# Re-placing the per-step feed-forward and row-sum uses in the four-bank PSUM ring, with the `ffn1` bank for the last two transposes of the quantised integers

A Trainium2 kernel in raw Bass, reviewed for correctness before it was run.

## The reference

~~~python
import numpy as np
import jax
import jax.numpy as jnp
def _softmax(x, axis=-1):
    return jax.nn.softmax(x, axis=axis)
def _gelu(x):
    return jax.nn.gelu(x, approximate=True)
def _silu(x):
    return jax.nn.silu(x)
def _sigmoid(x):
    return jax.nn.sigmoid(x)
def _layernorm(x, axis=-1, eps=1e-05):
    m = jnp.mean(x, axis=axis, keepdims=True)
    v = jnp.var(x, axis=axis, keepdims=True)
    return (x - m) / jnp.sqrt(v + eps)
def _scatter_add(tgt, idx, src, axis=0):
    return tgt.at[idx].add(src)
def _segment_sum(src, seg, n):
    return jax.ops.segment_sum(src, seg, n)
kernel_name = 'mk_adaln_ffn_d1_seqx_r2_d1fd78'
def setup_inputs(seed: int=0):
    np.random.seed(seed)
    _w = jnp.asarray
    def _rec_inputs():
        import jax
        import jax.numpy as jnp
        _rk = jax.random.key(seed)
        x = 7.22e-05 + 1 * jax.random.normal(jax.random.fold_in(_rk, 1), (8, 512, 1024), jnp.float32)
        _lenS = 512 - jax.random.randint(jax.random.fold_in(_rk, 7), (8,), 0, max(1, 512 // 4) + 1, jnp.int32)
        _lenS2 = 512 - jax.random.randint(jax.random.fold_in(_rk, 8), (8,), 0, max(1, 512 // 4) + 1, jnp.int32)
        cond_2048 = jax.random.bernoulli(jax.random.fold_in(_rk, 11), 0.8975, (8, 1024)).astype(jnp.float32)
        return (x, cond_2048)
    x, cond_2048 = _rec_inputs()
    def _L0_cond_setup():
        import jax, jax.numpy as jnp
        import numpy as np
        import math
        D_MODEL = 512
        NUM_HEAD = 16
        NEG_INF = -1e+30
        key = jax.random.key(seed)
        k_x, k_m, k_q, k_k, k_v = jax.random.split(key, 5)
        B, C, T = (4, D_MODEL, 1024)
        x = jax.random.normal(k_x, (B, C, T), dtype=jnp.float32)
        mask = (jax.random.uniform(k_m, (B, T)) < 0.9).astype(jnp.float32)
        limit = math.sqrt(6.0 / (C + C))
        Wq = jax.random.uniform(k_q, (C, C), minval=-limit, maxval=limit, dtype=jnp.float32)
        Wk = jax.random.uniform(k_k, (C, C), minval=-limit, maxval=limit, dtype=jnp.float32)
        Wv = jax.random.uniform(k_v, (C, C), minval=-limit, maxval=limit, dtype=jnp.float32)
        b = jnp.zeros((1,), dtype=jnp.float32)
        return {'x': x, 'mask': mask, 'Wq': Wq, 'Wk': Wk, 'Wv': Wv, 'b': b}
    _L0_cond_all = _L0_cond_setup()
    _L0_cond_in = {k: v for k, v in _L0_cond_all.items() if k in ('Wq', 'Wk', 'Wv', 'b')}
    del _L0_cond_all
    def _L0_ffn_setup():
        import jax, jax.numpy as jnp
        import numpy as np
        EPS = 1e-07
        def per_token_quant_int8(x, eps=EPS):
            absmax = jnp.max(jnp.abs(x), axis=-1, keepdims=True)
            scale = jnp.maximum(absmax, eps) / 127.0
            q = jnp.clip(jnp.round(x / scale), -128, 127).astype(jnp.int8)
            return (q, scale)
        key = jax.random.key(seed)
        k1, k2, k3, k4 = jax.random.split(key, 4)
        B, S, IN, OUT = (4, 2048, 1024, 1024)
        x = jax.random.normal(k1, (B, S, IN), dtype=jnp.float32)
        weight = jax.random.randint(k2, (OUT, IN), -127, 128, dtype=jnp.int32).astype(jnp.int8)
        w_scale = jax.random.uniform(k3, (OUT, 1), dtype=jnp.float32) * 0.01 + 0.0001
        bias = jax.random.normal(k4, (OUT,), dtype=jnp.float32)
        return {'x': x, 'weight': weight, 'w_scale': w_scale, 'bias': bias}
    _L0_ffn_all = _L0_ffn_setup()
    _L0_ffn_in = {k: v for k, v in _L0_ffn_all.items() if k in ('weight', 'w_scale', 'bias')}
    del _L0_ffn_all
    return {'x': x, 'cond_2048': cond_2048, 'L0_cond_Wq': _L0_cond_in['Wq'], 'L0_cond_Wk': _L0_cond_in['Wk'], 'L0_cond_Wv': _L0_cond_in['Wv'], 'L0_cond_b': _L0_cond_in['b'], 'L0_ffn_weight': _L0_ffn_in['weight'], 'L0_ffn_w_scale': _L0_ffn_in['w_scale'], 'L0_ffn_bias': _L0_ffn_in['bias']}
def reference(x, cond_2048, L0_cond_Wq, L0_cond_Wk, L0_cond_Wv, L0_cond_b, L0_ffn_weight, L0_ffn_w_scale, L0_ffn_bias):
    import jax
    import jax.numpy as jnp
    def _L0_cond_ref(x, mask, Wq, Wk, Wv, b):
        import jax, jax.numpy as jnp
        import numpy as np
        import math
        D_MODEL = 512
        NUM_HEAD = 16
        NEG_INF = -1e+30
        B, C, T = x.shape
        H = NUM_HEAD
        Dh = C // H
        def proj(W):
            y = jnp.einsum('oc,bct->bto', W, x)
            return y.reshape(B, T, H, Dh).transpose(0, 2, 1, 3)
        Q, K, V = (proj(Wq), proj(Wk), proj(Wv))
        att = jnp.einsum('bhqd,bhkd->bhqk', Q, K) * (1.0 / math.sqrt(Dh))
        att = att + b[0]
        m = mask[:, None, None, :]
        att = att * m + (1.0 - m) * NEG_INF
        att = jax.nn.softmax(att, axis=-1)
        y = jnp.einsum('bhqk,bhkd->bhqd', att, V)
        y = y.transpose(0, 2, 1, 3).reshape(B, T, C)
        return y.transpose(0, 2, 1)
    def _L0_ffn_ref(x, weight, w_scale, bias):
        import jax, jax.numpy as jnp
        import numpy as np
        EPS = 1e-07
        def per_token_quant_int8(x, eps=EPS):
            absmax = jnp.max(jnp.abs(x), axis=-1, keepdims=True)
            scale = jnp.maximum(absmax, eps) / 127.0
            q = jnp.clip(jnp.round(x / scale), -128, 127).astype(jnp.int8)
            return (q, scale)
        q, in_scale = per_token_quant_int8(x)
        acc = jnp.einsum('bsk,nk->bsn', q, weight, preferred_element_type=jnp.int32)
        out = acc.astype(jnp.float32) * in_scale * w_scale[:, 0] + bias
        return out.astype(jnp.float16)
    x = x + _L0_ffn_ref(_L0_cond_ref(x, cond_2048, L0_cond_Wq, L0_cond_Wk, L0_cond_Wv, L0_cond_b), L0_ffn_weight, L0_ffn_w_scale, L0_ffn_bias)
    return x
_drawn_inputs = setup_inputs
def setup_inputs(seed=0):
    import zlib
    import numpy as np
    out = dict(_drawn_inputs(seed))
    spreads = {}
    factors = {}
    for name, (base, spread) in spreads.items():
        noise = np.random.default_rng([zlib.crc32(name.encode()), seed]).standard_normal(out[name].shape)
        drawn = base * np.exp(spread * noise) if base else spread * noise
        out[name] = jnp.asarray(drawn.astype(out[name].dtype))
    for name, factor in factors.items():
        out[name] = (out[name] * factor).astype(out[name].dtype)
    return out
~~~

## The kernel before

This version passed the check below.

Parts that the change does not touch are left out, as marked.

~~~python
from contextlib import ExitStack
import concourse.bass as bass
from concourse import mybir
ALU = mybir.AluOpType
ACT = mybir.ActivationFunctionType
AX_X = mybir.AxisListType.X
F32 = mybir.dt.float32
F32R = mybir.dt.float32r
BF16 = mybir.dt.bfloat16
F16 = mybir.dt.float16
I8 = mybir.dt.int8
I32 = mybir.dt.int32
P = 128
B, C, T = 8, 512, 1024
H, DH = 16, 32
GH = P // DH
G = H // GH
STEPS = B * G
CT = C // P
TT = T // P
N = 512
QH = T // N
NEG = -1e30
LIFT = 2.0 ** 33
EPS = 1e-07
MAGIC = 1.5 * 2.0 ** 23
ROW_BIAS = 3 * DH
ROW_MAX = ROW_BIAS + 2
ROWS = ROW_MAX + 2
UNITS = QH * TT * GH
PAIRS = GH * TT
CHUNK = PAIRS // 2
LOADS_K, LOADS_Q = 16 * 5, 16 * 3
LOADED_Q, LOADED_K = (0, 2), (0, 1)
RING = 8
PAIRS_OF_TILES = ((0, 1), (2, 3), (4, 5), (6, 7))
PAIRED = ((0, 2, 3), (0, 1, 2))
FIRST = 1
ADDED = ((2, 3, 5, 7), (6, 3, 5, 7))
ADDS = len(ADDED[0])
FREED = [{FIRST: 1, **{tile: k + 1 for k, tile in enumerate(added)}} for added in ADDED]
LAST = STEPS - 1
OWN = 20
EARLY = (UNITS - OWN) // 2
HALVES = 2 * PAIRS
BURST = 2 * GH
RINGS = 4
WARM_FIRST, WARM_LAST = 8, 20
TURN_1, SUMS_1, TURN_0, TURN_Q, SUMS_0 = 20, 27, 52, 55, 59
FFN, SKEW = SUMS_0, SUMS_1
EXTRAS = {TURN_1: ("turn",), SUMS_1: ("sums",), TURN_0: ("turn",), TURN_Q: ("turn_q",),
          SUMS_0: ("unused", "sums", "ffn0", "ffn1")}
USES = [(kind, t) for t in range(UNITS) for kind in ("max",) + EXTRAS.get(t, ())]
PLACE = {use: i for i, use in enumerate(USES)}
assert len(USES) % RINGS == 0
ROUND, INTS = 43, 51
SCORES = 3
MAX_ROWS = 16
GROUPS = 3 * TT
STAGES = 2 * CT
PROJECTED = GROUPS * B
def wait(eng, sem, value):
    if not isinstance(value, int) or value > 0:
        eng.wait_ge(sem, value)
def score_bank(s, t):
    if isinstance(s, int) and s == LAST and t > SKEW:
        return (t - SKEW - 1 + SCORES) % (SCORES + 1)
    return (t - (t > SKEW)) % SCORES
def score_before(s, t):
    earlier = [(i - UNITS, score_bank(None, i)) for i in range(UNITS)] + [(i, score_bank(s, i)) for i in range(t)]
    used = [i for i, bank in earlier if bank == score_bank(s, t)]
    return used[-1] if used else None
def max_of_slot(s, t):
    return (s + 1, (t - OWN) // 2) if t >= OWN else (s, (t + UNITS - OWN) // 2)
def has_max(t, ahead):
    return ahead or t < OWN
def load_q(eng, qk_d, q_stack, s, par, half, k, loaded):
    part = (0, 0, 1)[k]
    rows = qk_d[part][bass.ds(s * P, P), half * N:(half + 1) * N].rearrange("(h r) t -> r h t", h=GH)
    eng.dma_start(q_stack[par][k * DH:(k + 1) * DH, half, :, :].bitcast(F32), rows).then_inc(loaded[par], 16)
# ... lines 81 to 87 left out
def landed(all_parts, n):
    return all_parts + (all_parts - 16) * (n - 1)
def set_rows(nc, q_stack, k_stack, stack_set):
    nc.gpsimd.memset(k_stack[ROW_BIAS:ROWS, :, :].bitcast(F32), 1.0).then_inc(stack_set, 1)
# ... lines 92 to 119 left out
def project(nc, x, mask, wqT, wkT, wvT, qk_d, v_d, bias_d, cond_b, fw, wT, ws_rep, fb_rep, w_scale, f_bias,
# ... lines 121 to 124 left out
    QHI, QLO, KHI, KLO = range(4)
    with ExitStack() as ctx:
        sb = lambda name, shape, dt: ctx.enter_context(nc.sbuf_tensor(name, shape, dt))
        sem = lambda name: sems.enter_context(nc.semaphore(name))
# ... lines 129 to 170 left out
        V_BANKS = tuple((bank + SCORES - TT) % SCORES for bank in range(SCORES))
        TURN_BANK = banks[7]
        TURN_AFTER = CHUNK + 2
        TURN_STORE = TURN_AFTER * 4 // (3 * CT)
# ... lines 175 to 245 left out
        def _(pe):
            def product(par, kind, i, k, bank):
                a, term = divmod(k, 3)
                wp, xp = ((w_hi, x_hi), (w_hi, x_lo), (w_lo, x_hi))[term]
                if kind < 2:
                    g, th = divmod(i, 2)
                    lhsT = wp[:, kind, a, g * P:(g + 1) * P]
                    rhs = xp[par][:, a, th * N:(th + 1) * N]
                else:
                    lhsT = xp[par][:, a, i * P:(i + 1) * P]
                    rhs = wp[:, kind, a, :]
                return pe.matmul(bank[:, :], lhsT, rhs, start=(k == 0), stop=(k == 3 * CT - 1))
            def batch(b, par, last=False):
                first = isinstance(b, int) and b == 0
                if first:
                    for a in range(CT):
# ... lines 262 to 267 left out
                        for i in range(TT):
                            for k in (3 * a + 1, 3 * a + 2):
                                mm = product(par, 0, i, k, banks[i])
                            if a == CT - 1:
                                mm.then_inc(proj_done, 1)
                for n in range(TT if first else 0, GROUPS - TT if last else GROUPS):
                    kind, i = divmod(n, TT)
                    if first and i == 0:
# ... lines 276 to 282 left out
                    elif kind == 1:
                        pe.wait_ge(q_lo_done, TT * b + i + 1)
                    else:
                        pe.wait_ge(k_scaled_done, TT * b + i + 1)
                    for k in range(3 * CT):
                        mm = product(par, kind, i, k, banks[i])
                    mm.then_inc(proj_done, 1)
                if last:
# ... lines 291 to 293 left out
                    for i in range(TT):
                        if i < len(V_BANKS):
                            pe.wait_ge(k_scaled_done, TT * b + V_BANKS[i] + 1)
                        else:
                            pe.wait_ge(v_done, TT * b + i - len(V_BANKS) + 1)
                        for k in range(3 * CT):
# ... lines 300 to 326 left out
        def _(act):
# ... lines 328 to 344 left out
            def batch(b, par, last=False):
                for n in range(GROUPS):
# ... lines 347 to 356 left out
                    elif kind == 1:
                        act.wait_ge(k_scaled_done, TT * b + i + 1)
                        nc.scalar.activation(part_hi[:, slot, half], k_scaled[:, i % 2, :], ACT.Copy).then_inc(k_hi_done, 1)
                    else:
                        act.wait_ge(proj_done, GROUPS * b + n + 1)
                        wait(act, v_stored[i % 2], 16 * (b * TT // 2 + i // 2))
                        bank = banks[V_BANKS[i % len(V_BANKS)] if last else i]
                        nc.scalar.activation(v_out[:, i % 2, :], bank[:, :], ACT.Copy).then_inc(v_done, 1)
                        if last and i == TURN_STORE - 1:
# ... lines 366 to 381 left out
        def _(dve):
# ... lines 383 to 394 left out
            def batch(b, par):
# ... lines 396 to 403 left out
                for i in range(TT):
                    th = i % 2
                    if i == 0:
                        dve.wait_ge(mask_loaded[par], 16 * (b // 2 + 1) if isinstance(b, int) else 8 * (b - par) + 16)
                    dve.wait_ge(proj_done, GROUPS * b + TT + i + 1)
                    wait(dve, k_lo_done, TT * b + i - 1)
# ... lines 410 to 445 left out
        def _(pool):
# ... lines 447 to 455 left out
            def batch(b, par, last=False):
                if last:
# ... lines 458 to 460 left out
                    pool.wait_ge(stack_set, 2)
                else:
                    split_x(b + 1, 1 - par)
                for i in range(TT):
# ... lines 465 to 476 left out
def attend(nc, x, qk_d, v_d, bias_d, fw, ws_rep, fb_rep, out,
# ... lines 478 to 481 left out
    with ExitStack() as ctx:
        sb = lambda name, shape, dt: ctx.enter_context(nc.sbuf_tensor(name, shape, dt))
        sem = lambda name: sems.enter_context(nc.semaphore(name))
# ... lines 485 to 491 left out
        q_int = sb("q_int", [P, T], BF16)
        qT = sb("qT", [P, TT, P], BF16)
        absmax = sb("absmax", [P, 2], F32)
        floor = sb("floor", [P, 1], F32)
# ... lines 496 to 502 left out
        score = banks[0:SCORES]
        score = score + [ring[PLACE["unused", SUMS_0] % RINGS]]
        pv = banks[7]
        res = v_out[:, :, :].rearrange("p a c -> p (a c)")
# ... lines 507 to 516 left out
        ffn_done = sem("ffn_done")
        exp_done = sem("exp_done")
        y_raw_done = sem("y_raw_done")
        sums_out = sem("sums_out")
        qT_out = sem("qT_out")
        recip_done = sem("recip_done")
        factor_done = sem("factor_done")
        y_done = sem("y_done")
        absmax_done = sem("absmax_done")
        floor_done = sem("floor_done")
        scale_done = sem("scale_done")
        inv_done = sem("inv_done")
        rounded = sem("rounded")
        q_done = sem("q_done")
        prod_done = sem("prod_done")
        acc_done = sem("acc_done")
        pair_begun = sem("pair_begun")
        pair_done = [sem(f"pair_done{i}") for i in range(len(PAIRS_OF_TILES))]
        half_done = sem("half_done")
        last_rounded = sem("last_rounded")
        last_q_done = sem("last_q_done")
        last_half_done = sem("last_half_done")
        last_res_done = sem("last_res_done")
        res_done = sem("res_done")
        def halves_before(s, half):
            return QH * s + half
        def pairs_before(s, half, i):
            return s * sum(i in paired for paired in PAIRED) + half * (i in PAIRED[0])
        def ring_of(use):
            return ring[PLACE[use] % RINGS]
        def all_steps(eng, body):
            body(0, 0, prev=False)
            body(1, 1)
            body(2, 0)
            with eng.Fori(1, STEPS // 2 - 2) as pair:
                body(2 * pair + 1, 1)
                body(2 * pair + 2, 0)
            body(STEPS - 3, 1)
            body(STEPS - 2, 0)
            body(STEPS - 1, 1, ahead=False)
        def uses(s, par):
            return (s - par) // 2 + 1
        @block.sync
        def _(sp):
            def store_out(s, half):
                sp.wait_ge(res_done, 2 * s + half + 1)
                sp.dma_start(out[bass.ds(s * P, P), half * N:(half + 1) * N],
                             res[:, half * N:(half + 1) * N]).then_inc(out_stored, 16)
            def step(s, par, prev=True, ahead=True):
                first = isinstance(s, int) and s == 0
                second = not isinstance(s, int) or s >= 2
                if ahead and not first:
                    sp.wait_ge(score_done, UNITS * s)
                    for part in range(2):
                        load_bias(sp, bias_d, k_stack, s + 1, 1 - par, part, k_loaded)
                    for k in LOADED_K:
                        load_k(sp, qk_d, k_stack, s + 1, 1 - par, k, k_loaded)
# ... lines 574 to 576 left out
                store_max(sp, q_stack, max_parts, par, 1, max_rows)
                if ahead:
                    for k in (0, 1, 2) if first else LOADED_Q:
                        load_q(sp, qk_d, q_stack, s + 1, 1 - par, 1, k, q2_loaded)
                    if first:
# ... lines 582 to 585 left out
                if not isinstance(s, int) or s + 2 < STEPS:
                    sp.wait_ge(score_done, UNITS * s + UNITS // 2)
                    for k in LOADED_Q:
                        load_q(sp, qk_d, q_stack, s + 2, par, 0, k, q1_loaded)
                if ahead:
                    sp.wait_ge(max_lo_done, 2 * s + 3)
                    store_max(sp, q_stack, max_parts, 1 - par, 0, max_rows)
            sp.wait_ge(proj_done, PROJECTED)
            for k in range(3):
                load_q(sp, qk_d, q_stack, 1, 1, 0, k, q1_loaded)
            for k in range(3):
                load_k(sp, qk_d, k_stack, 1, 1, k, k_loaded)
            sp.wait_ge(stack_set, 3)
            for part in range(2):
                load_bias(sp, bias_d, k_stack, 1, 1, part, k_loaded)
            all_steps(sp, step)
            store_out(LAST - 1, 0)
            store_out(LAST - 1, 1)
            sp.wait_ge(out_stored, 32 * LAST)
            sp.dma_start(res[:, :], x[LAST * P:STEPS * P, :]).then_inc(res_loaded, 16)
            store_out(LAST, 0)
            sp.wait_ge(last_res_done, 1)
            sp.dma_start(out[LAST * P:STEPS * P, N:2 * N], res[:, N:2 * N]).then_inc(out_stored, 16)
            sp.wait_ge(out_stored, 32 * STEPS)
        @block.tensor
        def _(pe):
            def taken(s, use):
                kind, t = use
                if kind == "unused":
                    return False
                if not isinstance(s, int):
                    return True
                if kind == "max":
                    return 0 <= max_of_slot(s, t)[0] < STEPS
                if use == ("turn", TURN_0):
                    return 0 <= s < LAST
                if use in (("turn", TURN_1), ("sums", SUMS_0)):
                    return 0 <= s < STEPS
                return 0 <= s - 1 < STEPS
            def wait_ring(s, use):
                kind, t = use
                if kind == "max":
                    own, pair = max_of_slot(s, t)
                    pe.wait_ge(neg_max_done, HALVES * own + 2 * pair + t % 2 + 1)
                elif kind == "sums":
                    pe.wait_ge(sums_out, 2 * s + (t == SUMS_0))
                elif kind == "turn":
                    pe.wait_ge(max_lo_done, 2 * s + (2 if t == TURN_1 else 3))
                elif kind == "turn_q":
                    pe.wait_ge(qT_out, s)
                else:
                    pe.wait_ge(prod_done, 2 * s - (kind == "ffn0"))
            def take_ring(s, use):
                if isinstance(s, int) and s == 0 and PLACE[use] < RINGS:
                    pe.wait_ge(neg_max_done, 2 * EARLY)
                else:
                    back, i = s, PLACE[use] - RINGS
                    while True:
                        if i < 0:
                            back, i = back - 1, i + len(USES)
                        if taken(back, USES[i]):
                            break
                        i -= RINGS
                    wait_ring(back, USES[i])
                return ring_of(use)
            def scores(s, par, t):
                half, kt, h = t // (TT * GH), t // GH % TT, t % GH
# ... lines 653 to 656 left out
                if score_before(s, t) is None:
                    pe.wait_ge(neg_max_done, HALVES * STEPS)
                else:
                    wait(pe, exp_done, UNITS * s + score_before(s, t) + 1)
                pe.matmul(score[score_bank(s, t)][:, :], k_stack[par][0:ROWS, h, kt * P:(kt + 1) * P],
                          q_stack[par][0:ROWS, half, h, :], start=True, stop=True).then_inc(score_done, 1)
            def next_max(s, par, t):
                own, pair = max_of_slot(s, t)
                stack = 1 - par if t >= OWN else par
                if t % 2 == 0:
                    if isinstance(own, int) and (own, pair) == (1, 0):
# ... lines 668 to 676 left out
                    if pair in (CHUNK, CHUNK + 2 * GH):
                        wait(pe, q2_doubled, 2 * (own - 2) + (pair - CHUNK) // (2 * GH) + 1)
                row_max(pe, take_ring(s, ("max", t)), q_stack, k_stack, stack, pair, t % 2, rowmax_done)
            def weigh(s, par, kt):
                half = kt // TT
# ... lines 682 to 685 left out
                    wait(pe, y_raw_done, 2 * s + half)
                for h in range(GH):
                    mm = pe.matmul(pv[h * DH:(h + 1) * DH, :], v_in[:, par, kt % TT, h * DH:(h + 1) * DH],
                                   probs[:, kt % RING, h, :], start=(kt % TT == 0), stop=(kt % TT == TT - 1))
                mm.then_inc(pv_done, 1)
            def sum_rows(s, half, buf):
                if isinstance(s, int) and (s, half) == (0, 0):
                    pe.wait_ge(const_set, 3)
                pe.wait_ge(acc_done, ADDS * halves_before(s, half) + ADDS)
                for h in range(GH):
                    mm = pe.matmul(buf[h * DH:(h + 1) * DH, 0:N], ones[:, :], acc[:, half, h, :], start=True, stop=True)
                mm.then_inc(sum_done, 1)
            def sum_tile(tile, buf, start=False, stop=False):
                if tile == PAIRS_OF_TILES[0][1]:
                    pe.wait_ge(pair_done[0], 16 * QH * STEPS)
                else:
                    pe.wait_ge(exp_done, UNITS * LAST + GH * (TT + tile + 1))
                for h in range(GH):
                    mm = pe.matmul(buf[h * DH:(h + 1) * DH, 0:N], ones[:, :], probs[:, tile, h, :], start=start, stop=stop)
                if stop:
                    mm.then_inc(sum_done, 1)
            def turn_q(s):
                if isinstance(s, int) and s == 0:
                    pe.wait_ge(ident16_set, 1)
                    pe.wait_ge(fw_done, 1)
                pe.wait_ge(q_done, s + 1)
                if isinstance(s, int) and s == LAST:
                    pe.wait_ge(last_q_done, 1)
                buf16 = take_ring(s + 1, ("turn_q", TURN_Q))[:, :].bitcast(BF16)
                for tt in range(TT):
                    tr = pe.transpose(buf16[:, tt * P:(tt + 1) * P], q_int[:, tt * P:(tt + 1) * P], ident16[:, :])
                tr.then_inc(qT_done, 1)
            def ffn(s):
                pe.wait_ge(qT_out, s + 1)
                for half in range(2):
                    buf = take_ring(s + 1, (f"ffn{half}", FFN))
                    cols = slice(half * N, (half + 1) * N)
                    for tt in range(TT):
                        mm = pe.matmul(buf[:, :], qT[:, tt, :], fw[:, tt, cols], start=(tt == 0), stop=(tt == TT - 1))
                    mm.then_inc(ffn_done, 1)
            def step(s, par, prev=True, ahead=True):
                for t in range(UNITS):
                    scores(s, par, t)
                    if has_max(t, ahead):
                        next_max(s, par, t)
                    if t == GH - 1 and prev:
                        for kt in (QH * TT - 2, QH * TT - 1):
                            weigh(s - 1, 1 - par, kt)
                    if t % BURST == GH - 1 and t > GH:
                        for kt in (t // GH - 2, t // GH - 1):
                            weigh(s, par, kt)
                    if t == TURN_1:
                        turn_max(pe, take_ring(s, ("turn", t)), neg_max, ident, s, 1, joined, maxT_done)
                    if t == SUMS_1 and prev:
                        sum_rows(s - 1, 1, take_ring(s, ("sums", t)))
                    if t == TURN_0 and ahead:
                        turn_max(pe, take_ring(s, ("turn", t)), neg_max, ident, s + 1, 0, joined, maxT_done)
                    if t == TURN_Q and prev:
                        turn_q(s - 1)
                    if t == SUMS_0 and ahead:
                        sum_rows(s, 0, take_ring(s, ("sums", t)))
                    if not ahead and t == UNITS - 13:
                        last_sums = take_ring(s, ("sums", SUMS_0))
                        sum_tile(2, last_sums, start=True)
                    if not ahead and t == UNITS - 5:
                        for tile in (3, 4, 5):
                            sum_tile(tile, last_sums)
                    if t == FFN and prev:
                        ffn(s - 1)
                    if not ahead and t == UNITS - 1:
                        pe.wait_ge(prod_done, 2 * LAST - 1)
                        sum_rows(s, 0, ring_of(("ffn0", FFN)))
                        for kt in (QH * TT - 2, QH * TT - 1):
                            weigh(s, par, kt)
                        for tile in (6, 7, 1):
                            sum_tile(tile, last_sums, stop=tile == 1)
                        for i in range(WARM_LAST):
                            pe.matmul(score[0][:, :], k_stack[par][0:ROWS, 0, 0:P], q_stack[par][0:ROWS, 1, 0, :], start=True, stop=True)
            for s in range(STEPS):
                step(s, s % 2, prev=s > 0, ahead=s < LAST)
            turn_q(LAST)
            ffn(LAST)
        @block.scalar
        def _(act):
            def exps(s, t):
                half, kt, h = t // (TT * GH), t // GH % TT, t % GH
                if h == 0:
                    wait(act, pv_done, QH * TT * s + t // GH - RING + 1)
                    before = halves_before(s, half) - 1
                    if kt in FREED[1 - half]:
                        wait(act, acc_done, ADDS * before + FREED[1 - half][kt])
                    else:
                        wait(act, pair_done[kt // 2], 16 * pairs_before(s, half, kt // 2))
                act.wait_ge(score_done, UNITS * s + t + 1)
                nc.scalar.activation(probs[:, kt, h, :], score[score_bank(s, t)][:, :], ACT.Exp).then_inc(exp_done, 1)
            def take_y(s, half):
                act.wait_ge(pv_done, QH * TT * s + (half + 1) * TT)
                wait(act, y_done, 2 * (s - 1) + half + 1)
# ... lines 784 to 808 left out
            def double_q2(s, i):
                act.wait_ge(q2_loaded[s % 2], landed(LOADS_Q, uses(s, s % 2)))
                nc.scalar.activation(q_stack[s % 2][DH:2 * DH, 1, 2 * i:2 * i + 2, :],
                                     q_stack[s % 2][0:DH, 1, 2 * i:2 * i + 2, :].bitcast(F32), ACT.Copy).then_inc(q2_doubled, 1)
            def step(s, prev=True, ahead=True):
                for t in range(UNITS):
                    exps(s, t)
                    if prev and ahead and t == 19:
                        double_k(s + 1, 0)
                    if prev and ahead and t == 27:
                        for h in range(1, GH):
                            double_k(s + 1, h)
                    if prev and ahead and t == 35:
                        double_q2(s + 1, 0)
                    if t == GH - 1 and prev:
                        take_y(s - 1, 1)
                    if t == TURN_1:
                        high_max(nc, act, ring_of(("turn", t)), max_parts, marks, s, 1, maxT_done, max_rows, max_hi_done)
                    if t == UNITS // 2 + GH - 1:
                        take_y(s, 0)
                    if prev and ahead and t == SUMS_0:
                        double_q2(s + 1, 1)
                    if s + 2 < STEPS and t == SUMS_0:
                        double_q1(s + 2)
                    if t == ROUND and prev:
                        round_rows(s - 1)
                    if t == INTS and prev:
                        make_ints(s - 1)
                        if s >= 2:
                            store_out(s - 2, 1)
                    if t == SUMS_0 and prev:
                        load_res(s - 1)
                    if t == TURN_0 and ahead:
                        high_max(nc, act, ring_of(("turn", t)), max_parts, marks, s + 1, 0, maxT_done, max_rows, max_hi_done)
            for i in range(2):
                act.wait_ge(part_stored[i], 16 * B * STAGES)
            for s in range(STEPS):
                step(s, prev=s > 0, ahead=s < LAST)
            round_rows(LAST, slice(0, N))
            make_ints(LAST, slice(0, N))
        @block.vector
        def _(dve):
# ... lines 851 to 855 left out
            nc.vector.memset(magic[:, 1:2], -MAGIC).then_inc(const_set, 1)
            def recip(s, half, buf):
                dve.wait_ge(sum_done, 2 * s + half + 1)
                wait(dve, recip_done, 2 * s + half)
# ... lines 860 to 875 left out
            def scales(s):
                dve.wait_ge(absmax_done, 2 * s + 2)
                dve.wait_ge(floor_done, s + 1)
                wait(dve, prod_done, 2 * s)
                nc.vector.tensor_scalar(scale[:, :], absmax[:, 1:2], floor[:, 0:1], 1.0 / 127.0, ALU.max, ALU.mult).then_inc(scale_done, 1)
                dve.wait_ge(scale_done, s + 1)
                nc.vector.reciprocal(inv_scale[:, :], scale[:, :]).then_inc(inv_done, 1)
            def normalise_last():
                dve.wait_ge(factor_done, 2 * STEPS)
                dve.wait_ge(pv_done, QH * TT * STEPS)
                dve.wait_ge(q_done, LAST)
                nc.vector.tensor_tensor(y[:, N:2 * N], pv[:, :], factor[:, 1, :], ALU.mult).then_inc(y_done, 1)
            def round_last():
                dve.wait_ge(inv_done, STEPS)
                nc.vector.tensor_scalar(y[:, N:2 * N], y[:, N:2 * N], inv_scale[:, 0:1], MAGIC, ALU.mult, ALU.add).then_inc(last_rounded, 1)
                dve.wait_ge(last_rounded, 1)
                dve.wait_ge(qT_done, LAST)
                nc.vector.tensor_scalar(q_int[:, N:2 * N], y[:, N:2 * N], -MAGIC, None, ALU.add).then_inc(last_q_done, 1)
            def finish_last():
                dve.wait_ge(prod_done, 2 * STEPS)
                dve.wait_ge(res_done, 2 * LAST)
                nc.vector.tensor_tensor(half16[:, 1, :], prod[:, 1, :], fb_rep[:, N:2 * N], ALU.add).then_inc(last_half_done, 1)
                dve.wait_ge(last_half_done, 1)
                dve.wait_ge(res_loaded, 16 * STEPS)
                nc.vector.tensor_tensor(res[:, N:2 * N], res[:, N:2 * N], half16[:, 1, :], ALU.add).then_inc(last_res_done, 1)
            def take_qT(s):
                dve.wait_ge(qT_done, s + 1)
                wait(dve, ffn_done, 2 * s)
                nc.vector.tensor_copy(qT[:, :, :].rearrange("p a b -> p (a b)"), ring_of(("turn_q", TURN_Q))[:, :].bitcast(BF16)[:, 0:T]).then_inc(qT_out, 1)
            def scale_product(s, half):
                dve.wait_ge(ffn_done, 2 * s + half + 1)
                wait(dve, half_done, 2 * (s - 1) + half + 1)
                nc.vector.scalar_tensor_tensor(prod[:, half, :], ring_of((f"ffn{half}", FFN))[:, :], scale[:, 0:1],
                                               ws_rep[:, half * N:(half + 1) * N], ALU.mult, ALU.mult).then_inc(prod_done, 1)
            def step(s, par, prev=True, ahead=True):
                for t in range(UNITS):
                    if has_max(t, ahead):
                        own, pair = max_of_slot(s, t)
                        reduce_max(nc, dve, ring_of(("max", t)), half_max, own, pair, t % 2, rowmax_done, neg_max_done)
                    if t == OWN - 1:
                        join_max(nc, dve, half_max, neg_max, s, 1, neg_max_done, joined)
                    if t == GH - 1 and prev:
                        spread(s - 1, 0)
                    if t == TURN_1 - 1 and prev:
                        take_absmax(s - 1, 0)
                        take_floor(s - 1)
                    if t == TURN_1:
                        low_max(nc, dve, ring_of(("turn", t)), max_parts, marks, s, 1, max_hi_done, max_lo_done)
                    if t == SUMS_1 and prev:
                        recip(s - 1, 1, ring_of(("sums", t)))
                    if t == SUMS_1 + 4 and prev:
                        spread(s - 1, 1)
                    if t == ROUND - 4 and prev:
                        take_absmax(s - 1, 1)
                        scales(s - 1)
                    if t == OWN + 2 * CHUNK - 1 and ahead:
                        join_max(nc, dve, half_max, neg_max, s + 1, 0, neg_max_done, joined)
                    if t == TURN_0 and ahead:
                        low_max(nc, dve, ring_of(("turn", t)), max_parts, marks, s + 1, 0, max_hi_done, max_lo_done)
                    if t == TURN_Q and prev:
                        take_qT(s - 1)
                    if t == SUMS_0 and ahead:
                        recip(s, 0, ring_of(("sums", t)))
                    if t == FFN and prev:
                        for half in range(2):
                            scale_product(s - 1, half)
            for s in range(STEPS):
                step(s, s % 2, prev=s > 0, ahead=s < LAST)
            recip(LAST, 0, ring_of(("ffn0", FFN)))
            spread(LAST, 0)
            take_absmax(LAST, 0)
            take_floor(LAST)
            recip(LAST, 1, ring_of(("sums", SUMS_0)))
            spread(LAST, 1)
            normalise_last()
            take_absmax(LAST, 1)
            scales(LAST)
            round_last()
            take_qT(LAST)
            for half in range(2):
                scale_product(LAST, half)
            finish_last()
        @block.gpsimd
        def _(pool):
            pool.wait_ge(proj_done, PROJECTED)
            for i in range(2):
                pool.wait_ge(part_stored[i], 16 * B * STAGES)
            set_rows(nc, q_stack[1], k_stack[1], stack_set)
            pool.wait_ge(stack_set, 4)
            nc.gpsimd.memset(ident16[:, :], 0.0).then_inc(zeroed, 1)
            pool.wait_ge(zeroed, 1)
            nc.gpsimd.affine_select(out=ident16[:, :], in_=ident16[:, :], compare_op=ALU.not_equal, fill=1.0, base=0,
                                    pattern=[[-1, P]], channel_multiplier=1).then_inc(ident16_set, 1)
            def begin_pair(s, half, i):
                a, b = PAIRS_OF_TILES[i]
# ... lines 971 to 975 left out
            def add(s, half, k):
                tile = ADDED[half][k]
                if tile % 2 == 1 and tile // 2 in PAIRED[half]:
                    pool.wait_ge(pair_done[tile // 2], 16 * (pairs_before(s, half, tile // 2) + 1))
                else:
                    pool.wait_ge(exp_done, UNITS * s + GH * (half * TT + tile + 1))
                if k == 0:
                    pool.wait_ge(pair_done[0], 16 * (halves_before(s, half) + 1))
                    wait(pool, sum_done, halves_before(s, half) - 1)
                    first = probs[:, FIRST, :, :]
                else:
                    pool.wait_ge(acc_done, ADDS * halves_before(s, half) + k)
                    first = acc[:, half, :, :]
# ... lines 989 to 1000 left out
            def add_residual(s, half):
# ... lines 1002 to 1004 left out
                nc.gpsimd.tensor_tensor(res[:, cols], res[:, cols], half16[:, half, :], ALU.add).then_inc(res_done, 1)
            def step(s, par, prev=True, ahead=True):
                second = not isinstance(s, int) or s >= 2
                if prev:
# ... lines 1009 to 1030 left out
                add(s, 0, 3)
                if ahead:
                    begin_pair(s, 1, 1)
                    begin_pair(s, 1, 2)
# ... lines 1035 to 1043 left out
def program(nc, x, mask, wqT, wkT, wvT, cond_b, wT, w_scale, f_bias, out):
    x = x.rearrange("b c t -> (b c) t")
    out = out.rearrange("b c t -> (b c) t")
    qk_d = [nc.dram_tensor(f"qk_part{i}", [B * C, T], F32, kind="Internal").ap() for i in range(4)]
    v_d = nc.dram_tensor("v_steps", [STEPS, P, TT, P], F32, kind="Internal").ap()
    bias_d = [nc.dram_tensor(f"bias_part{i}", [STEPS, T], F32, kind="Internal").ap() for i in range(2)]
    with ExitStack() as ctx:
        fw = ctx.enter_context(nc.sbuf_tensor("fw", [P, TT, T], BF16))
        ws_rep = ctx.enter_context(nc.sbuf_tensor("ws_rep", [P, T], F32))
        fb_rep = ctx.enter_context(nc.sbuf_tensor("fb_rep", [P, T], F32))
        q_stack = [ctx.enter_context(nc.sbuf_tensor(f"q_stack{i}", [P, QH, GH, N], F32R)) for i in range(2)]
        k_stack = [ctx.enter_context(nc.sbuf_tensor(f"k_stack{i}", [P, GH, T], F32R)) for i in range(2)]
        half_max = ctx.enter_context(nc.sbuf_tensor("half_max", [P, 2, CHUNK, 2], F32))
        neg_max = ctx.enter_context(nc.sbuf_tensor("neg_max", [P, 2, 2 * CHUNK], F32))
        max_parts = ctx.enter_context(nc.sbuf_tensor("max_parts", [2 * CHUNK, 2, P], F32R))
        marks = ctx.enter_context(nc.sbuf_tensor("marks", [2 * CHUNK, 2], F32))
        ident = ctx.enter_context(nc.sbuf_tensor("ident", [P, P], F32))
        v_out = ctx.enter_context(nc.sbuf_tensor("v_out", [P, 2, C], F32))
        v_in = ctx.enter_context(nc.sbuf_tensor("v_in", [P, 2, TT, P], F32))
        score = [ctx.enter_context(nc.psum_tensor(f"score{i}", [P, N], F32)) for i in range(SCORES)]
        ring = [ctx.enter_context(nc.psum_tensor(f"ring{i}", [P, N], F32)) for i in range(RINGS)]
        pv = ctx.enter_context(nc.psum_tensor("pv", [P, N], F32))
        banks = score + ring + [pv]
        stack_set, rowmax_done, neg_max_done, ident_set, joined, maxT_done, max_hi_done, max_lo_done, proj_done, v_done, fw_done = (
            ctx.enter_context(nc.semaphore(name)) for name in
            ("stack_set", "rowmax_done", "neg_max_done", "ident_set", "joined", "maxT_done", "max_hi_done", "max_lo_done",
             "proj_done", "v_done", "fw_done"))
        k_loaded, q1_loaded, q2_loaded, max_rows, v_stored, v_loaded, part_stored = (
            [ctx.enter_context(nc.semaphore(f"{name}{i}")) for i in range(2)]
# ... lines 1073 to 1081 left out
def kernel(x, cond_2048, L0_cond_Wq, L0_cond_Wk, L0_cond_Wv, L0_cond_b, L0_ffn_weight, L0_ffn_w_scale, L0_ffn_bias):
# ... lines 1083 to 1093 left out
    for name, a in laid_out.items():
        a = np.ascontiguousarray(a)
        arrays[name] = a
        aps.append(nc.dram_tensor(name, a.shape, mybir.dt.from_np(a.dtype), kind="ExternalInput").ap())
    aps.append(nc.dram_tensor("out", (B, C, T), F32, kind="ExternalOutput").ap())
    program(nc, *aps)
    r = run_bass_kernel_spmd(nc, [arrays], core_ids=[0])
    return r.results[0]["out"]
~~~

## The change

The change reorders the four ring uses at slot 59, so the feed-forward products take the first two places and the row sums of half 0 take the last. TensorE and VectorE issue that work in the same new order, so the feed-forward result no longer queues behind the row sums. In the last step the row-sum accumulator opens early, at slot 51, and now occupies the bank where the transposed integers would land. The last two transposes therefore use the `ffn1` bank, and the ring bookkeeping (`taken`, `turned_q`) is told so.

~~~diff
--- before.py
+++ after.py
@@ -48,9 +48,9 @@
 WARM_FIRST, WARM_LAST = 8, 20
 TURN_1, SUMS_1, TURN_0, TURN_Q, SUMS_0 = 20, 27, 52, 55, 59
 FFN, SKEW = SUMS_0, SUMS_1
 EXTRAS = {TURN_1: ("turn",), SUMS_1: ("sums",), TURN_0: ("turn",), TURN_Q: ("turn_q",),
-          SUMS_0: ("unused", "sums", "ffn0", "ffn1")}
+          SUMS_0: ("ffn0", "ffn1", "unused", "sums")}
 USES = [(kind, t) for t in range(UNITS) for kind in ("max",) + EXTRAS.get(t, ())]
 PLACE = {use: i for i, use in enumerate(USES)}
 assert len(USES) % RINGS == 0
 ROUND, INTS = 43, 51
@@ -541,8 +541,10 @@
         def halves_before(s, half):
             return QH * s + half
         def pairs_before(s, half, i):
             return s * sum(i in paired for paired in PAIRED) + half * (i in PAIRED[0])
+        def turned_q(s):
+            return ("ffn1", FFN) if s >= LAST - 1 else ("turn_q", TURN_Q)
         def ring_of(use):
             return ring[PLACE[use] % RINGS]
         def all_steps(eng, body):
             body(0, 0, prev=False)
@@ -614,8 +616,10 @@
                 if kind == "unused":
                     return False
                 if not isinstance(s, int):
                     return True
+                if kind == "turn_q":
+                    return 0 <= s - 1 < LAST - 1
                 if kind == "max":
                     return 0 <= max_of_slot(s, t)[0] < STEPS
                 if use == ("turn", TURN_0):
                     return 0 <= s < LAST
@@ -710,9 +714,9 @@
                     pe.wait_ge(fw_done, 1)
                 pe.wait_ge(q_done, s + 1)
                 if isinstance(s, int) and s == LAST:
                     pe.wait_ge(last_q_done, 1)
-                buf16 = take_ring(s + 1, ("turn_q", TURN_Q))[:, :].bitcast(BF16)
+                buf16 = take_ring(s + 1, turned_q(s))[:, :].bitcast(BF16)
                 for tt in range(TT):
                     tr = pe.transpose(buf16[:, tt * P:(tt + 1) * P], q_int[:, tt * P:(tt + 1) * P], ident16[:, :])
                 tr.then_inc(qT_done, 1)
             def ffn(s):
@@ -741,18 +745,18 @@
                     if t == TURN_0 and ahead:
                         turn_max(pe, take_ring(s, ("turn", t)), neg_max, ident, s + 1, 0, joined, maxT_done)
                     if t == TURN_Q and prev:
                         turn_q(s - 1)
-                    if t == SUMS_0 and ahead:
-                        sum_rows(s, 0, take_ring(s, ("sums", t)))
                     if not ahead and t == UNITS - 13:
                         last_sums = take_ring(s, ("sums", SUMS_0))
                         sum_tile(2, last_sums, start=True)
                     if not ahead and t == UNITS - 5:
                         for tile in (3, 4, 5):
                             sum_tile(tile, last_sums)
                     if t == FFN and prev:
                         ffn(s - 1)
+                    if t == SUMS_0 and ahead:
+                        sum_rows(s, 0, take_ring(s, ("sums", t)))
                     if not ahead and t == UNITS - 1:
                         pe.wait_ge(prod_done, 2 * LAST - 1)
                         sum_rows(s, 0, ring_of(("ffn0", FFN)))
                         for kt in (QH * TT - 2, QH * TT - 1):
@@ -900,9 +904,9 @@
                 nc.vector.tensor_tensor(res[:, N:2 * N], res[:, N:2 * N], half16[:, 1, :], ALU.add).then_inc(last_res_done, 1)
             def take_qT(s):
                 dve.wait_ge(qT_done, s + 1)
                 wait(dve, ffn_done, 2 * s)
-                nc.vector.tensor_copy(qT[:, :, :].rearrange("p a b -> p (a b)"), ring_of(("turn_q", TURN_Q))[:, :].bitcast(BF16)[:, 0:T]).then_inc(qT_out, 1)
+                nc.vector.tensor_copy(qT[:, :, :].rearrange("p a b -> p (a b)"), ring_of(turned_q(s))[:, :].bitcast(BF16)[:, 0:T]).then_inc(qT_out, 1)
             def scale_product(s, half):
                 dve.wait_ge(ffn_done, 2 * s + half + 1)
                 wait(dve, half_done, 2 * (s - 1) + half + 1)
                 nc.vector.scalar_tensor_tensor(prod[:, half, :], ring_of((f"ffn{half}", FFN))[:, :], scale[:, 0:1],
@@ -933,13 +937,13 @@
                     if t == TURN_0 and ahead:
                         low_max(nc, dve, ring_of(("turn", t)), max_parts, marks, s + 1, 0, max_hi_done, max_lo_done)
                     if t == TURN_Q and prev:
                         take_qT(s - 1)
-                    if t == SUMS_0 and ahead:
-                        recip(s, 0, ring_of(("sums", t)))
                     if t == FFN and prev:
                         for half in range(2):
                             scale_product(s - 1, half)
+                    if t == SUMS_0 and ahead:
+                        recip(s, 0, ring_of(("sums", t)))
             for s in range(STEPS):
                 step(s, s % 2, prev=s > 0, ahead=s < LAST)
             recip(LAST, 0, ring_of(("ffn0", FFN)))
             spread(LAST, 0)
~~~

## The check

The check is the build for the chip, then a run in the instruction-level simulator with its race detector on. The run must end, and the outputs must be finite and agree with the reference within bounds. The ways it can end:

A. it passes
B. a data race: two accesses to the same memory (SBUF, PSUM or DRAM) that nothing orders, a PSUM bank conflict among them
C. a semaphore race: a wait that different increments can meet, or an increment or clear that is not ordered with a wait and can change what the wait sees
D. deadlock or hang: instructions wait on each other for ever, whether the build finds the cycle, the simulator stops, or the run times out
E. NaN or inf turns up in an output or on the way
F. wrong values: finite, but they differ from the reference by more than the check allows
G. a read of memory that was never written or still holds another tile's data, or an access out of bounds
H. the build refuses the kernel: no space, an operand or instruction that the hardware rules do not allow, or a check of the builder such as low-precision accumulation
I. the chip stops the program with an error

## The review, before the run

**Ring arithmetic.** `USES` has 64 max slots plus 8 extras, 72 entries, so the assert holds. The four entries at slot 59 permute places 64 to 67, and every max and turn place is unchanged.
- `ffn0` moves to ring 0, `ffn1` to ring 1, `unused` to ring 2 and `sums`/59 to ring 3.
- `turn_q` (place 59) and turn/52 (place 55) stay on ring 3. Turn/20 and sums/27 stay on ring 1.
- TensorE and VectorE both resolve banks through `PLACE`, so they agree.

**Ordinary step, slot 59.**
- TensorE issues max 59, `ffn0`, `ffn1`, then `sum_rows`. The predecessors are max 56, max 57 and max 59.
- VectorE runs `reduce_max` 59, two `scale_product`s, then `recip`, in matching order.
- Max 60 waits `prod_done >= 2s-1`, max 61 waits `2s`, max 62 skips `unused` back to max 58, and max 63 waits `sums_out >= 2s+1`. All of these come before `reduce_max` 60 on VectorE, so there is no cycle.
- `scale_product(s-1)` needs `half_done` of step s-2. The visible accumulator reuse waits `sum_done >= halves_before(s, half) - 1`, at most 2s within step s. It does not need `sum_rows(s, 0)`.
- TensorE now stalls at max 60 rather than max 62. Exp waits on Pool count whole tiles (multiples of four units), and scores 59 and 60 are already issued, so no new tile is withheld.
- Step 0 has no ffn uses. Max 60 and 61 fall back to max 56 and 57, and sums/59 to max 59.

**Fourth score bank in the last step.** It is now ring 2. Ring 2 holds only max uses, and its first score (t=28) waits `neg_max_done >= 2048`, which covers every max read. Nothing else touches ring 2 afterwards.

**Last step, ring 3.** `last_sums` opens at t=51. The walk back skips max 59, `turn_q` (`0 <= 30 < 30` is false), turn/52 and the later maxes. It ends at max 19 with `neg_max_done >= 2048`. No other write reaches ring 3 until `recip(LAST, 1, ...)`, so the accumulation over tiles 2, 3, 4, 5, 6, 7, 1 is undisturbed. Had `taken` still claimed `turn_q` here, t=51 would wait for a transpose issued at t=55.

**Last step, ring 1.**
- `turn_q(30)` takes `ffn1` and walks back to sums/27, waiting `sums_out >= 62`. That is `recip(30, 1)`, issued at t=27.
- `take_qT(30)` reads the same bank through `turned_q`.
- `ffn(30)` waits `qT_out >= 31` before overwriting ring 1. Its ring 0 predecessor is max 16.

**Ring 0 at t=63.** `sum_rows(31, 0)` waits `prod_done >= 61`, exactly `scale_product(30, 0)`.

**Tail: the place that deserves least trust.** `take_ring(32, ("ffn1", 59))` treats sums/27 at s=32 as taken. It therefore waits `sums_out >= 64` rather than `prod_done >= 62`, the wait that names ring 1's real last reader, `scale_product(30, 1)`.
- The value is reachable if each of the 64 `recip` calls increments once; that body is left out. The earlier `sums_out` waits imply it, and the 64th comes before `take_qT(LAST)`.
- The read is still ordered: `scales(31)` has `wait(dve, prod_done, 2 * s)`, which is 62. The chain then runs `scale_done`, `inv_done`, `last_rounded`, `last_q_done`, and `turn_q(31)` waits `last_q_done >= 1`.
- `ffn1(31)` is covered by `qT_out >= 32`.
- `ffn0(31)` on ring 0 follows `recip(31, 0)` through the factor and quantise chain, as before, and also through `sums_out >= 64`.

**Other checks.**
- The bf16 view of one bank is 1024 columns, filled by eight transposes and read in full.
- `start=True` follows for every later group, so no stale written-bits matter.
- `turned_q` compares only Python integers, because TensorE and VectorE unroll over `range(STEPS)`.
- Arithmetic and dtypes are unchanged. `sum_done`, `prod_done` and `sums_out` each keep one incrementing engine and their own order.

Chances: A 92%, B 3%, C 1%, D 2%, E 0.3%, F 1%, G 0.4%, H 0.2%, I 0.1%.
Forecast: A.

## The result

The version passed the check. It also gave the right result on a Trainium2 chip.

## An earlier try

An earlier version of this change deadlocked:

~~~text
DeadlockException: Deadlock detected!
simulate(): machine quiescent with 10 timeline(s) still parked — deadlock:
  core 0 I-16658: parked on SemWait { wait: SyncWait { sync_type: semaphore, id: 172, ant_name: Some("qT_out"), wait_mode: sem_ge_imm, wait_value: Some(31), wait_reg: None }, receive_overhead_ns: 12 }
  core 0 I-22972: parked on SemWait { wait: SyncWait { sync_type: semaphore, id: 164, ant_name: Some("score_done"), wait_mode: sem_ge_imm, wait_value: Some(2037), wait_reg: None }, receive_overhead_ns: 8 }
  core 0 I-22974: parked on DeviceAcquire { device: Engine { engine: Activation, component: WAIT_STAGE }, role: OTHER, parts: DeviceParts { mask: 65535, mode: 0 } }
  core 0 I-22976: parked on DeviceAcquire { device: Engine { engine: Activation, component: WAIT_STAGE }, role: OTHER, parts: DeviceParts { mask: 65535, mode: 0 } }
  core 0 I-22978: parked on DeviceAcquire { device: Engine { engine: Activation, component: WAIT_STAGE }, role: OTHER, parts: DeviceParts { mask: 65535, mode: 0 } }
  core 0 I-22981: parked on DeviceAcquire { device: Engine { engine: Activation, component: WAIT_STAGE }, role: OTHER, parts: DeviceParts { mask: 65535, mode: 0 } }
[cut]
~~~

From that version to this one:

~~~diff
--- before.py
+++ after.py
@@ -611,18 +611,20 @@
             sp.wait_ge(out_stored, 32 * STEPS)
         @block.tensor
         def _(pe):
             def taken(s, use):
                 kind, t = use
                 if kind == "unused":
                     return False
                 if not isinstance(s, int):
                     return True
+                if kind == "turn_q":
+                    return 0 <= s - 1 < LAST - 1
                 if kind == "max":
                     return 0 <= max_of_slot(s, t)[0] < STEPS
                 if use == ("turn", TURN_0):
                     return 0 <= s < LAST
                 if use in (("turn", TURN_1), ("sums", SUMS_0)):
                     return 0 <= s < STEPS
                 return 0 <= s - 1 < STEPS
             def wait_ring(s, use):
                 kind, t = use
~~~

## Which parts matter

Each of these was run through the same check:

- the change without its part at lines 52 to 52 (from `SUMS_0: ("unused", "sums", "ffn0", "ffn1")}`) of the kernel before: passed the check

## Why

The risk sits in the last step, s = 31, where the row-sum accumulator opens at t = 51 (`if not ahead and t == UNITS - 13:`) and closes at t = 63.

**Ring 3, row sums against transposes.** With the new order, `("sums", 59)` has place 67 and `("turn_q", 55)` place 59. Both fall on ring 3.

The earlier try lacked only the new rule in `taken`. Its walk from place 67 passed place 63 (max 59, not taken) and stopped at place 59, so TensorE waited `qT_out >= 31` at t = 51.
- In TensorE's code, `turn_q(30)` stands at t = 55, after that wait.
- Its `qT_done` feeds `take_qT(30)` on VectorE, the source of the 31st `qT_out`.
- TensorE therefore waited for its own later work.

The report agrees: one instruction is parked on `qT_out` with `wait_value: Some(31)`. ScalarE is held behind `score_done` 2037 = 64 · 31 + 53, the score at t = 52, which TensorE never reached.

`return 0 <= s - 1 < LAST - 1` makes place 59 not taken at s = 31. The walk then goes on to max 19 and waits `neg_max_done >= 2048`, which does not depend on later TensorE work.

**The two halves of the repair belong together.** The rule is true only because `turned_q` moves transposes 30 and 31 to the `ffn1` bank. With the rule but without the move, `turn_q(30)` would write ring 3 at t = 55, inside the open accumulation, and damage the partial sums (not run).

**Ring 1 now serves twice for each of the last two products.** `turn_q(30)` takes it after `sums_out >= 62`, the reader of sums/27. `ffn(30)` then overwrites the transposes, and the walk again names sums/27, not the transposes. The guard is `pe.wait_ge(qT_out, s + 1)` at the head of `ffn`. Without that line the product could overwrite bytes that `take_qT` still reads (not run).

**Ring 1 in the tail.** `take_ring(32, ("ffn1", FFN))` waits `sums_out >= 64`, because sums/27 counts as taken at s = 32. The real earlier reader is `scale_product(30, 1)`. It is ordered by `wait(dve, prod_done, 2 * s)` in `scales(31)`, which is 62, then through `scale_done`, `inv_done` and `last_rounded` to `pe.wait_ge(last_q_done, 1)`.

**Ring 0.** At t = 63, `pe.wait_ge(prod_done, 2 * LAST - 1)` is 61, the count after `scale_product(30, 0)`. The row sums of half 0 may then take the bank.

**Ring 2.** `unused` at place 66 gives the fourth score bank to a ring that otherwise holds only row maxima. Its first score waits `neg_max_done >= 2048`.

**Ordinary steps.** Max 60 and 61 wait `prod_done` 2s − 1 and 2s, and max 63 waits `sums_out >= 2s + 1`. VectorE issues all three producers before `reduce_max` 60.

The run with line 52 put back also passed. There the row sums return to ring 1 and `ffn1` to ring 3, and both engines still look banks up through `PLACE`. So the swapped issue order, `turned_q` and the `taken` rule pass the check under either placement. The placement is not what makes the kernel correct; it is what calls for the move of the last transposes and, with it, the `taken` rule. The kernel before, with the old placement and the old issue order, passed with neither. Once `turned_q` is in, the rule is needed under the old placement too: there the walk of `turn_q(30)` from place 67 would stop at place 59 and wait for its own `qT_out` (worked out from the code, not run).

**Not settled.** No run removes `turned_q` alone or the swapped issue order alone. The line that increments `sums_out` is left out above. No timing is shown.

## On a chip

A simulator pass leaves open the interleaving on silicon: the Trainium skill's "PSUM — Partial Sum Buffer" says the chip does not arbitrate two engines on one bank and quadrant, and that a mistake over written-bits shows only as wrong numbers. Here the version was also run on a Trainium2 chip and gave the right result, which covers the timings that occurred there.

## The review in hindsight

The forecast was right. The deciding step was the walk from `("sums", 59)` at t = 51, done place by place with `taken` evaluated at s = 31. It included the remark "Had `taken` still claimed `turn_q` here, t=51 would wait for a transpose issued at t=55", which is the cycle the earlier try ran into.

The review also did not stop at what `take_ring` names. In the tail it saw that the walk gives `sums_out >= 64` instead of the real last reader, and it found the separate chain through `prod_done`, `scales` and `last_q_done`. For `ffn1(31)` it named `qT_out >= 32` as the cover, and for `ffn(30)` `qT_out >= 31`.

It did not say that the swapped order would pass under the old placement too, as the run with line 52 put back shows. The forecast did not need that.

## What to carry to other kernels

When buffer uses are re-placed in a ring whose waits come from a walk over earlier uses, redo the walk for every use, above all for one that is opened earlier than its place in the list, as in a special last step. If the walk stops at a use that the same engine issues later, the engine waits for itself. If a use is then moved to another bank, check the table that says which uses are taken and change it where a walk would otherwise stop at a use that the same engine issues later, and for every later use of the borrowed bank, find the wait or chain of waits that orders it after the bank's last reader, because the walk may no longer name that reader.
